# A change to a kernel

A Trainium2 kernel in Tile. Each change is traced through the code before it is run; then its result is given, and at the end why.

## The inputs

From the reference program:

~~~python
kernel_name = 'mk_conv_seq_d2_conv_nchw96_9faea7'
~~~

The reference program's inputs, by name, type and shape:

~~~text
x: float32 [32, 96, 56, 56]
L0_conv_w1: float32 [576, 96, 1, 1]
L0_conv_g1: float32 [576]
L0_conv_b1: float32 [576]
L0_conv_m1: float32 [576]
L0_conv_v1: float32 [576]
L0_conv_w2: float32 [576, 1, 3, 3]
L0_conv_g2: float32 [576]
L0_conv_b2: float32 [576]
L0_conv_m2: float32 [576]
L0_conv_v2: float32 [576]
L0_conv_se_w1: float32 [24, 576, 1, 1]
L0_conv_se_b1: float32 [24]
L0_conv_se_w2: float32 [576, 24, 1, 1]
L0_conv_se_b2: float32 [576]
L0_conv_w3: float32 [96, 576, 1, 1]
L0_conv_g3: float32 [96]
L0_conv_b3: float32 [96]
L0_conv_m3: float32 [96]
L0_conv_v3: float32 [96]
L1_conv_fdh_w: float32 [96, 1, 7, 1]
L1_conv_fdh_b: float32 [96]
L1_conv_fdw_w: float32 [96, 1, 1, 7]
L1_conv_fdw_b: float32 [96]
L1_conv_cp1_w: float32 [24, 288, 1, 1]
L1_conv_cp1_b: float32 [24]
L1_conv_cp2_w: float32 [96, 24, 1, 1]
L1_conv_cp2_b: float32 [96]
L1_conv_sdh_w: float32 [3, 1, 15, 1]
L1_conv_sdh_b: float32 [3]
L1_conv_sdw_w: float32 [3, 1, 1, 15]
L1_conv_sdw_b: float32 [3]
L1_conv_sr1_w: float32 [3, 1, 3, 3]
L1_conv_sr1_b: float32 [3]
L1_conv_sr2_w: float32 [1, 3, 1, 1]
L1_conv_sr2_b: float32 [1]
L1_conv_off_w: float32 [18, 101, 3, 3]
L1_conv_off_b: float32 [18]
L1_conv_dg1_w: float32 [50, 101, 3, 3]
L1_conv_dg1_b: float32 [50]
L1_conv_dg2_w: float32 [1, 50, 1, 1]
L1_conv_dg2_b: float32 [1]
L1_conv_base_w: float32 [96, 96, 3, 3]
L1_conv_base_b: float32 [96]
L1_conv_def_w: float32 [96, 96, 3, 3]
L1_conv_def_b: float32 [96]
L1_conv_bn_g: float32 [96]
L1_conv_bn_b: float32 [96]
~~~

## The kernel

This version passes the check below. Parts that the changes do not touch are left out, as marked.

~~~python
from contextlib import ExitStack
import concourse.bass as bass
import concourse.tile as tile
from concourse import mybir, bass_isa
from concourse._compat import with_exitstack
FP = mybir.dt.float32
I32 = mybir.dt.int32
AF = mybir.ActivationFunctionType
ALU = mybir.AluOpType
AX = mybir.AxisListType
PSUM = bass.MemoryType.PSUM
DRAM = bass.MemoryType.DRAM
MAGIC = 12582912.0
C, H, W = 96, 56, 56
HW = H * W
HID, RED = 576, 24
NCH = 5
RB = 8
NB = H // RB
NBW = RB * W
HP, WP = H + 2, W + 2
V = W // 2 + 1
UB = H // NB
CA = C + 5
CJ = CA + 3
NOFF, NTAP = 18, 9
TPE = 3, 1, 5
PD = 2
HY, WY = H + 2 * PD, W + 2 * PD
ER = 7
EW = ER * W
NBD = H // RB
BW = NBW
TS = 4
NTX = W // TS
NTH = NTX // 2
TP = TS * TS
GROUPS = ((0, 3),), ((3, 5), (5, 7))
REACH = PD
SB = TS + 2 * REACH
NS = SB * SB
KP = NTAP * TP
BC = 64
QC = 32
KA = 7
DMID = CA // 2
OFF0 = 64
MAUX = OFF0 + NOFF
MID = C // 4
PT = 2 * W
TQ = RB // 2
GP = 112
GT = BW // GP
NP = C // 2
NPB = 16
NE = 6
CG = 8
NG = C // 2 // CG
WX = 64
NQB = 8
KG = 3
AHEAD = 1
READY = 1
KS = 15
TAB = HP * WP
EPS = 1e-5
HH = H // 2
HB = HH * W
SPREAD = 0.45
UNITS = [(c, 0) for c in range(4)] + [(4, None)] + [(c, 1) for c in range(4)]
def fake_quant(nc, pool, w, parts, tag):
    flat = w if len(w.shape) == 2 else w.rearrange("p a b -> p (a b)")
    n = flat.shape[1]
    mx = pool.tile([parts, 1], FP, name=f"mx_{tag}")
    nc.vector.tensor_reduce(mx, flat, AX.X, ALU.max, apply_absolute_value=True)
    top = pool.tile([parts, 1], FP, name=f"top_{tag}")
    nc.gpsimd.partition_all_reduce(top, mx, parts, bass_isa.ReduceOp.absmax)
    r127 = 1.0 / 127.0
    q0 = pool.tile([parts, 1], FP, name=f"q0_{tag}")
    nc.vector.tensor_scalar(q0, top, r127, None, ALU.mult)
    rest = pool.tile([parts, 1], FP, name=f"rest_{tag}")
    nc.vector.scalar_tensor_tensor(rest, q0, -128.0, top, ALU.mult, ALU.add)
    nc.vector.tensor_tensor(rest, rest, q0, ALU.add)
    scale = pool.tile([parts, 1], FP, name=f"scale_{tag}")
    nc.vector.scalar_tensor_tensor(scale, rest, r127, q0, ALU.mult, ALU.add)
    inv = pool.tile([parts, 1], FP, name=f"inv_{tag}")
    nc.vector.reciprocal(inv, scale)
    q = pool.tile([parts, n], FP, name=f"q_{tag}")
# ... lines 89 to 92 left out
def bn_affine(nc, pool, g, b, m, v, tag):
    shape = list(g.shape)
    std = pool.tile(shape, FP, name=f"std_{tag}")
    nc.vector.tensor_scalar(std, v, EPS, None, ALU.add)
    nc.scalar.activation(std, std, AF.Sqrt)
    nc.vector.reciprocal(std, std)
    inv = pool.tile(shape, FP, name=f"bninv_{tag}")
    nc.vector.tensor_tensor(inv, g, std, ALU.mult)
    sh = pool.tile(shape, FP, name=f"bnsh_{tag}")
    nc.vector.tensor_tensor(sh, m, inv, ALU.mult)
    nc.vector.tensor_tensor(sh, b, sh, ALU.subtract)
    return inv, sh
def bank(p):
    return p["mm"].tile([128, 512], FP, name="mm")
def hidden_constants(tc, ctx, a, p):
    nc = tc.nc
    cp = ctx.enter_context(tc.tile_pool(name="l0c", bufs=1))
    w = p["w0"] = {}
    for name, shape in (("w1", [C, HID]), ("w2", [128, NCH, 9]), ("w3", [128, NCH, C])):
        w[name] = cp.tile(shape, FP, name=name)
        nc.sync.dma_start(w[name], a[name + "L"])
    for name in ("sew1", "seb1", "sew2", "seb2"):
        w[name] = cp.tile(list(a[name].shape), FP, name=name)
        nc.scalar.dma_start(w[name], a[name])
    for name, parts in (("w1", C), ("w2", 128), ("w3", 128)):
        with tc.tile_pool(name=f"fq{name}", bufs=1) as tp:
            fake_quant(nc, tp, w[name], parts, name)
    with tc.tile_pool(name="l0v", bufs=1) as tp:
        vec = tp.tile([128, 8, NCH], FP, name="vec")
        nc.scalar.dma_start(vec, a["hidvec"])
        vec3 = tp.tile([C, 4], FP, name="vec3")
        nc.scalar.dma_start(vec3, a["bn3"])
        for n, v in ((1, vec[:, :4]), (2, vec[:, 4:]), (3, vec3.unsqueeze(2))):
            inv, sh = bn_affine(nc, tp, v[:, 0], v[:, 1], v[:, 2], v[:, 3], n)
            for key, t in ((f"inv{n}", inv), (f"sh{n}", sh)):
                w[key] = cp.tile(list(t.shape), FP, name=key)
                nc.vector.tensor_copy(w[key], t)
    p["hp"] = [cp.tile([128, HH + 2, WP], FP, name=f"hp{i}") for i in range(2)]
# ... lines 131 to 133 left out
def expand(nc, p, xts, unit):
# ... lines 135 to 141 left out
    def piece(parts, row0, rows):
        pt = bank(p)
        for p0, hf in parts:
            r0 = row0 - 1 + hf
            nc.tensor.matmul(pt[p0 : p0 + w1.shape[1], : rows * W], w1, xts[hf][:, r0 * W : (r0 + rows) * W],
                             start=True, stop=True)
        lo = parts[0][0]
        hi = parts[-1][0] + w1.shape[1]
        nc.scalar.activation(h1[lo:hi, row0 : row0 + rows, 1 : 1 + W],
                             pt[lo:hi, : rows * W].rearrange("p (h w) -> p h w", h=rows), AF.Silu,
                             bias=sh[lo:hi], scale=inv[lo:hi])
    if half is None:
        nc.vector.memset(h1[:64, 0, :], 0.0)
        nc.vector.memset(h1[64:, HH + 1, :], 0.0)
# ... lines 156 to 167 left out
def diagonals(nc, p):
    v = p["vp"].tile([128, NTAP, NTH, 2, TP], FP, name="v")
    v = v.rearrange("p k t s n -> p (k t s n)")[:, : NCH * len(TPE) * 128].rearrange("p (c k m) -> p c k m", c=NCH, m=128)
    for ch in range(NCH):
        for i, k in enumerate(TPE):
            nc.scalar.mul(v[:, ch, i], p["w"]["ident"], p["w0"]["w2"][:, ch, k : k + 1])
    return v
def hidden(tc, p, x, xn, h2d, pooled, defer):
    nc = tc.nc
    w = p["w0"]
    def rows_of(x, half):
        xt = p["xt"].tile([C, (HH + 1) * W], FP, name="xt")
        r0 = half * (HH - 1)
        nc.sync.dma_start(xt, x[:, r0 : r0 + HH + 1].rearrange("c h w -> c (h w)"))
        return xt
    xts = p.pop("xts", None) or [rows_of(x, 0), rows_of(x, 1)]
    for _ in expand(nc, p, xts, UNITS[0]):
        yield
    def finish(u, acc):
        ch = UNITS[u][0]
        flat = acc.rearrange("p h w -> p (h w)")
        nc.scalar.activation(flat, flat, AF.Silu, bias=w["sh2"][:, ch : ch + 1], scale=w["inv2"][:, ch : ch + 1],
                             accum_out=pooled[:, u : u + 1])
        nc.scalar.dma_start(h2d[u], flat)
    before = None
    for u, (ch, half) in enumerate(UNITS):
        h1 = p["h1"]
        more = expand(nc, p, xts, UNITS[u + 1]) if u + 1 < len(UNITS) else iter(())
        if xn is not None and u in (5, 8):
            p.setdefault("xts", []).append(rows_of(xn, int(u == 8)))
        acc = p["acch"].tile([128, HH, W], FP, name="acch")
        rows_of_tap = lambda dy: (int(half == 0 and dy == 0), HH - int(half == 1 and dy == 2))
        diag = p.get("diag")
        taps = [k for k in (4, 0, 1, 2, 3, 5, 6, 7, 8) if diag is None or k not in TPE]
        parts = []
        if diag is not None:
            for r0 in range(0, HH, ER):
                pt = bank(p)[:, :EW].rearrange("p (h w) -> p h w", h=ER)
                for i, k in enumerate(TPE):
# ... lines 207 to 209 left out
                    nc.tensor.matmul(pt[:, lo - r0 : hi - r0], diag[:, ch, i], h1[:, dy + lo : dy + hi, dx : dx + W],
                                     start=(i == 0), stop=(i == len(TPE) - 1))
                parts.append((slice(r0, r0 + ER), pt))
            next(more, None)
            yield
        for n, k in enumerate(taps):
# ... lines 216 to 226 left out
            if n % 2:
                if n == 3 and before:
                    finish(u - 1, before)
                next(more, None)
                yield
        for _ in more:
            pass
        before = acc
    defer(lambda: finish(len(UNITS) - 1, before))
def sigmoid(nc, out, src, bias):
    nc.scalar.activation(out, src, AF.Tanh, bias=bias, scale=0.5)
    nc.vector.tensor_scalar(out, out, 0.5, 0.5, ALU.mult, ALU.add)
def squeeze(nc, p, pooled):
    w = p["w0"]
    p1 = p["acc"].tile([128, 512], FP, name="acc")
    for u, (ch, _) in enumerate(UNITS):
        nc.tensor.matmul(p1[:RED, 0:1], w["sew1"][:, ch], pooled[:, u : u + 1],
                         start=(u == 0), stop=(u == len(UNITS) - 1))
    s1 = p["sp"].tile([RED, 1], FP, name="s1")
# ... lines 246 to 249 left out
    s2 = p["sp"].tile([128, NCH], FP, name="s2")
# ... lines 251 to 253 left out
    w3s = p["w3s"].tile([128, NCH, C], FP, name="w3s")
# ... lines 255 to 257 left out
def project_loads(nc, p, h2d, q, half):
    u0, u1 = ((0, NCH - 1), (NCH - 1, len(UNITS)))[half]
    hq = p["hq"].tile([128, u1 - u0, EW], FP, name=f"hq{half}")
    nc.sync.dma_start(hq, h2d[u0:u1, :, q * EW : (q + 1) * EW].rearrange("u p n -> p u n"))
    return [(UNITS[u][0], hq[:, u - u0]) for u in range(u0, u1)]
def residual_load(nc, p, x, q):
    xr = p["xc"].tile([C, EW], FP, name="xc")
    nc.gpsimd.dma_start(xr, x[:, q * ER : (q + 1) * ER].rearrange("c h w -> c (h w)"))
    return xr
def project(nc, p, rows):
    w, w3s = p["w0"], p["w3scaled"]
    pts = []
    for half in range(2):
        pts.append(bank(p))
        mine = [(ch, hq) for ch, hq in rows[half] if ch < NCH - 1]
        for i, (ch, hq) in enumerate(mine):
# ... lines 274 to 276 left out
    (_, both), = [r for r in rows[1] if r[0] == NCH - 1]
# ... lines 278 to 281 left out
    for half in range(2):
        o = p["o"].tile([C, EW], FP, name="o")
        nc.scalar.activation(o, pts[half][:C, :EW], AF.Identity, bias=w["sh3"], scale=w["inv3"])
        outs.append(o)
    yield outs
def dft_mag(nc, p, src, gate=None):
    w = p["w"]
    hwc = src.rearrange("c (h w) -> h c w", h=H)
    s1 = p["s1p"].tile([2 * WX, NP, 2 * V], FP, name="s1")
    if gate is None:
        parts = p["sq"].tile([2 * WX, 2, NPB * V], FP, name="sq")[: 2 * H, :, : NG * W].rearrange("p k (g w) -> p k g w", g=NG)
    x2s = []
    def load(g):
        if g < NG:
            x2 = p["x2"][p["n_x2"] % len(p["x2"])]
            p["n_x2"] += 1
            for half in range(2):
                c0 = half * C // 2 + g * CG
                nc.sync.dma_start(x2[half * H : (half + 1) * H, :, :W], hwc[:, c0 : c0 + CG])
            x2s.append(x2)
    def weigh(g):
        if gate is not None and g < NG:
            nc.gpsimd.tensor_tensor(x2s[g][:, :, :W], x2s[g][:, :, :W], gate.unsqueeze(1).to_broadcast([2 * H, CG, W]), ALU.mult)
    def sums(g):
        sq = bank(p)[: 2 * H, : CG * W].rearrange("h (c w) -> h c w", c=CG)
        nc.scalar.activation(sq, x2s[g][:, :, :W], AF.Square)
        for k, t in enumerate((x2s[g][:, :, :W], sq)):
            nc.vector.tensor_reduce(parts[:, k, g], t.rearrange("h c w -> h w c"), AX.X, ALU.add)
    for g in range(3):
        load(g)
    for _ in range(2):
# ... lines 313 to 315 left out
    yield
    if gate is not None:
        yield
    for g in range(NG):
        pt = bank(p)
        for i in range(CG // 2):
            nc.tensor.matmul(pt[:, i * 4 * V : (i + 1) * 4 * V],
                             x2s[g][:, 2 * i : 2 * i + 2, :].rearrange("h c w -> h (c w)"), w["FU"],
                             start=True, stop=True)
        if gate is None:
            sums(g)
        weigh(g + 2)
# ... lines 328 to 331 left out
    if gate is None:
        p["sums"] = p["sp"].tile([2 * H, 2, W], FP, name="sums")
# ... lines 334 to 337 left out
    for q0 in range(0, NP // 2, NQB):
        sq = p["sq"].tile([2 * WX, 2, 2, n], FP, name="sq")
# ... lines 340 to 354 left out
def resized_spectrum(nc, p, mag, name, scale=None):
    m2 = p["sp"].tile([2 * WX, V], FP, name=f"m_{name}")
    if scale is not None:
        nc.vector.tensor_tensor(mag, mag, scale.unsqueeze(2).to_broadcast([2 * WX, NP, V]), ALU.mult)
    nc.vector.tensor_reduce(m2, mag.rearrange("p q u -> p u q"), AX.X, ALU.add)
    yield
    pf = p["acc"].tile([128, 512], FP, name="acc")
    nc.tensor.matmul(pf[:V, : 2 * W], m2, p["w"]["RT2"], start=True, stop=True)
    rs = p["sp"].tile([V, 2, W], FP, name=name)
    nc.scalar.copy(rs.rearrange("p m w -> p (m w)"), pf[:V, : 2 * W])
    p["resized"] = rs
    yield
def attend(tc, p, b, x, h2d, pooled, x1, given=False):
    nc = tc.nc
    w = p["w"]
    if not given:
        NQ = HH // ER
# ... lines 372 to 374 left out
        for _ in range(2):
            yield
        for q in range(NQ):
            at = q, q + NQ
            xrs = [residual_load(nc, p, x, k) for k in at]
            outs = project(nc, p, rows)
            next(outs)
            yield
            if q + 1 < NQ:
                first = project_loads(nc, p, h2d, q + 1, 0)
            yield
            os = next(outs)
            if q + 1 < NQ:
                rows = [first, project_loads(nc, p, h2d, q + 1, 1)]
# ... lines 389 to 396 left out
    s3 = p["sp"].tile([H, 2, W], FP, name="s3")
    pm = p["acc"].tile([128, 512], FP, name="acc")
# ... lines 399 to 404 left out
    mas = p["sp"].tile([2 * WX, 2, NP], FP, name="mas")
    edge = p["sp"].tile([2 * WX, NP, NE], FP, name="edge")
# ... lines 407 to 409 left out
    for m in range(2):
        we = p["sp"].tile([2 * WX, NP, NE], FP, name="we")
        nc.vector.tensor_tensor(we, edge, w["wa"][:, m], ALU.mult)
        nc.vector.tensor_reduce(mas[:, m], we, AX.X, ALU.add)
    qs = p["sp"].tile([2 * WX, 2, 3, NP], FP, name="qs")
# ... lines 415 to 418 left out
    pc = p["acc"].tile([128, 512], FP, name="acc")
    for k in range(3):
        nc.tensor.matmul(pc[:NP, 8 + 2 * k : 10 + 2 * k], qs[:, 0, k], w["two"], start=True, stop=True)
    g = p["sp"].tile([NP, 3, 2], FP, name="g")
# ... lines 423 to 427 left out
    c1 = p["sp"].tile([2 * MID, 1], FP, name="c1")
# ... lines 429 to 431 left out
    c2 = p["sp"].tile([2 * MID, 2 * WX], FP, name="c2")
    nc.vector.tensor_scalar(c2, w["twoT"], c1, None, ALU.mult)
    ca = p["ca"].tile([C, 1], FP, name="ca")
# ... lines 435 to 438 left out
    cx = p["sp"].tile([2 * WX, NP], FP, name="cx")
# ... lines 440 to 442 left out
    p1 = p["acc"].tile([128, 512], FP, name="acc")
    t1 = p["sp"].tile([W, 3, H], FP, name="t1")
# ... lines 445 to 453 left out
    p2 = p["acc"].tile([128, 512], FP, name="acc")
# ... lines 455 to 459 left out
    p3 = p["acc"].tile([128, 512], FP, name="acc")
    r = p["sp"].tile([H, 3, W], FP, name="r")
# ... lines 462 to 466 left out
    sa = p["sp"].tile([H, W], FP, name="sa")
    nc.vector.tensor_scalar(sa, r[:, 0], w["sr2_w"](0, H), None, ALU.mult)
    for m in (1, 2):
        nc.vector.scalar_tensor_tensor(sa, r[:, m], w["sr2_w"](m, H), sa, ALU.mult, ALU.add)
    p4 = p["acc"].tile([128, 512], FP, name="acc")
    nc.tensor.matmul(p4[: 2 * H, :W], w["dup"], sa, start=True, stop=True)
    sa = p["sp"].tile([2 * H, W], FP, name="sa2")
    sigmoid(nc, sa, p4[: 2 * H, :W], w["half"]("sr2_b", 2 * H))
    yield
    sad = p["dp"].tile([1, HW], FP, name="sad")
    nc.gpsimd.dma_start(sad.rearrange("o (h w) -> (o h) w", h=H), sa[:H])
    p["sa", b] = sad
    yield
    yield from dft_mag(nc, p, x1, sa)
    yield
    yield from resized_spectrum(nc, p, p["magnitude"], "fy", cx)
    fy = p["resized"]
    pz = p["acc"].tile([128, 512], FP, name="acc")
    for m in range(2):
        nc.tensor.matmul(pz[:H, H : H + W], w["rows2"][:, m], fy[:, m], start=(m == 0), stop=(m == 1))
    fq = p["sp"].tile([H, W], FP, name="fq")
    nc.scalar.copy(fq, pz[:H, H : H + W])
    yield
    fqd = p["dp"].tile([1, H, W], FP, name="fqd")
    nc.gpsimd.dma_start(fqd.rearrange("o h w -> (o h) w"), fq)
    p["fq", b] = fqd
def load_rows(nc, p, yp, b, x1, r0, r1):
    rows = yp[:C, PD + r0 : PD + r1, PD : PD + W]
    nc.sync.dma_start(rows, x1.rearrange("c (h w) -> c h w", h=H)[:, r0:r1])
    sab = p["q2"].tile([C, RB, W], FP, name="sab")[:, : r1 - r0]
    nc.gpsimd.dma_start(sab, p["sa", b].rearrange("o (h w) -> o h w", h=H)[:, r0:r1].to_broadcast([C, r1 - r0, W]))
    return rows, sab
def attend_rows(nc, p, b, rows, sab):
    nc.vector.scalar_tensor_tensor(rows, rows, p["ca", b], sab, ALU.mult, ALU.mult)
def load_freq(nc, p, yp, b, r0, r1):
    nc.sync.dma_start(yp[CA - 1 : CA, PD + r0 : PD + r1, PD : PD + W], p["fq", b][:, r0:r1])
def conv3(nc, out, weights, yp, channels, j):
    view = out.rearrange("p (h w) -> p h w", h=RB)
    for k in range(NTAP):
        dy, dx = divmod(k, 3)
        r0 = j * RB + dy + PD - 1
        nc.tensor.matmul(view, weights[:, k], yp[:channels, r0 : r0 + RB, dx + PD - 1 : dx + PD - 1 + W],
                         start=(k == 0), stop=(k == NTAP - 1))
def aux_conv(nc, p, yp, j):
    w = p["w"]
    pa = bank(p)
    conv3(nc, pa[:MAUX, :BW], w["aux"], yp, CA, j)
    hid = p["hid"].tile([DMID, BW], FP, name="hid")
    nc.scalar.activation(hid, pa[:DMID, :BW], AF.Relu, bias=w["dg1b"])
    return hid, pa[OFF0 : OFF0 + NOFF, :BW]
def joint_conv(nc, p, yp, j, hid):
    w = p["w"]
    pa = bank(p)
    conv3(nc, pa[:, :BW], w["joint"], yp, CJ, j)
    nc.scalar.activation(hid, pa[:DMID, :BW], AF.Relu, bias=w["dg1b"][:DMID])
    yb = p["yb"].tile([C, BW], FP, name="yb")
    yield yb, pa[OFF0 : OFF0 + NOFF, :BW]
    nc.scalar.activation(yb[BC:], pa[OFF0 + QC :, :BW], AF.Identity, bias=w["cv"]("base_b")[BC:])
    pb = bank(p)
    for k in range(NTAP):
        dy, dx = divmod(k, 3)
        r0 = j * RB + dy + PD - 1
        nc.tensor.matmul(pb[k % 2 * BC : (k % 2 + 1) * BC, :BW].rearrange("p (h w) -> p h w", h=RB), w["base"][:, k],
                         yp[:C, r0 : r0 + RB, dx + PD - 1 : dx + PD - 1 + W], start=(k < 2), stop=(k > NTAP - 3))
    yield
    nc.scalar.activation(yb[:BC], pb[:BC, :BW], AF.Identity, bias=w["cv"]("base_b")[:BC])
    yield
    nc.vector.tensor_tensor(yb[:BC], yb[:BC], pb[BC:, :BW], ALU.add)
def offsets(nc, p, yp, j, top, hid, ybs, hds):
    w = p["w"]
    joint = joint_conv(nc, p, yp, j, hid)
    yb, pa = next(joint)
    ybs.append(yb)
    at = p["off"].tile([NOFF, NTX, 2, TP], FP, name="at")
    for s in range(2):
        nc.vector.tensor_copy(at[:, :, s].rearrange("o t (r c) -> o t r c", r=TS),
                              pa[:, s * BW // 2 : (s + 1) * BW // 2].rearrange("o (r t c) -> o t r c", r=TS, t=NTX))
    yield
    od = p["dp"].tile([NTX, 2, NOFF, TP], FP, name="od")
    nc.gpsimd.dma_start(od.rearrange("t s o p -> o (t s) p"), at.rearrange("o t s p -> o (t s) p"))
    yield
    next(joint)
    yield
    next(joint)
    yield
    next(joint, None)
    nc.vector.tensor_reduce(top, at.rearrange("o t s p -> o (t s p)"), AX.X, ALU.max, apply_absolute_value=True)
    for _ in range(4):
        yield
    ht = p["ht"].tile([SB * NTX, 4, KP], FP, name="ht")
    src = od.rearrange("t s o p -> t (s o p)").unsqueeze(0).to_broadcast([SB, NTX, 4 * KP])
    nc.sync.dma_start(ht.rearrange("q n k -> q (n k)"), src)
    for _ in range(6):
        yield
    p["tc"].keep_in_program_order(nc.scalar.activation(ht, ht, AF.Abs, bias=w["blk"]))
    nc.scalar.activation(ht, ht, AF.Relu, bias=w["one"], scale=-1.0)
    yield
    hd = p["dp"].tile([4, SB, NTX, KP], FP, name="hd")
    nc.scalar.dma_start(hd.rearrange("x i t n -> (i t) x n"), ht)
    hds.append(hd)
def weights_load(nc, p, hd, h):
    src = hd.rearrange("n i t k -> n i (t k)")[:, :, h * NTH * KP : (h + 1) * NTH * KP]
    wc = p["wc"].tile([2 * NS, NTH * KP], FP, name="wc")
    wr = p["wr"].tile([2 * NS, NTH * KP], FP, name="wr")
    for s in range(2):
        ps = slice(s * NS, (s + 1) * NS)
        nc.sync.dma_start(wc[ps], src[2 * s].unsqueeze(0).to_broadcast([SB, SB, NTH * KP]))
        nc.sync.dma_start(wr[ps], src[2 * s + 1].unsqueeze(1).to_broadcast([SB, SB, NTH * KP]))
    return wc, wr
def weights(nc, wc, wr):
    nc.vector.tensor_tensor(wc, wc, wr, ALU.mult)
    return wc
def block_channels(nc, p, yp, j, h):
    yt = p["yt"].tile([2 * NS, NTH, C], FP, name="yt")
    yb = p["ybl"].tile([C, NTH, 2, SB, SB], FP, name="ybl")
    src = yp[:C, j * RB : j * RB + SB, h * NTH * TS : h * NTH * TS + SB]
    for s in range(2):
        blocks = bass.AP(src.tensor, src.offset + s * TS * WY, [src.ap[0], [TS, NTH], [WY, SB], [1, SB]])
        nc.gpsimd.tensor_copy(yb[:, :, s], blocks)
    for lo, hi in ((0, 4), (4, NTH)):
        pt = bank(p)
        for t in range(lo, hi):
            nc.tensor.transpose(pt[:, (t - lo) * C : (t - lo + 1) * C], yb[:, t].rearrange("c s r x -> c (s r x)"),
                                p["w"]["ident"][:C, :C])
        nc.scalar.copy(yt[:, lo:hi].rearrange("p t c -> p (t c)"), pt[:, : (hi - lo) * C])
    return yt
def sample_tiles(nc, p, yt, s, v, group):
    pts = [(bank(p), bank(p)) for _ in group]
    for (lo, hi), pt in zip(group, pts):
        for t in range(lo, hi):
            for k in range(2):
                ps = slice(k * NS, (k + 1) * NS)
                nc.tensor.matmul(pt[k][:C, (t - lo) * KP : (t - lo + 1) * KP], yt[ps, t], s[ps, t * KP : (t + 1) * KP],
                                 start=True, stop=True)
    for (lo, hi), pt in zip(group, pts):
        for k in range(2):
            nc.scalar.copy(v[:C, :, lo:hi, k].rearrange("c k t p -> c t k p"),
                           pt[k][:C, : (hi - lo) * KP].rearrange("c (t k p) -> c t k p", t=hi - lo, k=NTAP))
def pack(nc, v):
    for i in range(3):
        nc.scalar.copy(v[C:, 1 + 2 * i : 3 + 2 * i], v[i * QC : (i + 1) * QC, KA:])
def deform(nc, p, pd, v, h):
    out = pd[:C, :BW].rearrange("c (q w) -> c q w", q=RB)[:, :, h * W // 2 : (h + 1) * W // 2]
    for k in range(KA):
        ks = slice(0, 128 if k else C)
        nc.tensor.matmul(out.rearrange("c q (t x) -> c t q x", x=TS), p["w"]["def"][ks, k],
                         v[ks, k].rearrange("c t s (r x) -> c t (s r) x", r=TS),
                         start=(k == 0), stop=(k == KA - 1))
def gate_of(nc, p, hid):
    pg = bank(p)
    nc.tensor.matmul(pg[:C, :BW], p["w"]["dg2"], hid, start=True, stop=True)
    return gate_from(nc, p, pg)
def gate_from(nc, p, pg):
    gate = p["q1"].tile([C, BW], FP, name="gate")
    nc.scalar.activation(gate, pg[:C, :BW], AF.Tanh, bias=p["w"]["half"]("dg2_b", C), scale=0.5)
    return gate
def gates_of(nc, p, hid):
    pgs = bank(p), bank(p)
    for i, pg in enumerate(pgs):
        ps = slice(i * NS, i * NS + DMID)
        nc.tensor.matmul(pg[:C, :BW], p["w"]["dg2p"][ps], hid[ps], start=True, stop=True)
    return [gate_from(nc, p, pg) for pg in pgs]
def base_conv(nc, p, j, yp):
    pb = bank(p)
    conv3(nc, pb[:C, :BW], p["w"]["base"], yp, C, j)
    yb = p["q1"].tile([C, BW], FP, name="yb")
    nc.scalar.activation(yb, pb[:C, :BW], AF.Identity, bias=p["w"]["cv"]("base_b"))
    return yb
def combine(nc, p, j, pd, yb, gate, st):
    z = p["q2"].tile([C, BW], FP, name="z")
    nc.vector.scalar_tensor_tensor(z, pd[:C, :BW], p["w"]["cv"]("def_b"), yb, ALU.add, ALU.subtract)
    nc.vector.scalar_tensor_tensor(z, gate, 1.0, z, ALU.add, ALU.mult)
    nc.vector.scalar_tensor_tensor(z, z, 0.5, yb, ALU.mult, ALU.add)
    nc.vector.bn_stats(st[:, j], z)
    return z
def constants(tc, ctx, a, p, gather=False):
    nc = tc.nc
    cp = ctx.enter_context(tc.tile_pool(name="l1c", bufs=1))
    w = p["w"] = {}
    p["cp"] = cp
    def load(name, key=None, bcast=None):
        src = a[name]
        shape = list(src.shape)
        if bcast:
            shape[0] = bcast
            src = src.to_broadcast(shape)
        t = cp.tile(shape, FP, name=f"c_{name}")
        nc.scalar.dma_start(t, src)
        w[key or name] = t
        return t
    load("ident")
    load("halves2")
    w["fold"], w["dup"] = w["halves2"][:, :H], w["halves2"][:H]
    for name in ("FU", "GV", "RT2", "two", "rows2"):
        load(name)
    if gather:
        load("baseW", "base")
        load("auxW", "aux")
    else:
        load("base0W", "base")
        load("jointW", "joint")
    load("defW" if gather else "def7", "def")
    load("cp1")
    for name in ("cp2", "cp2X", "twoT"):
        load(name)
    load("cp2bX")
    load("dg1b")
    load("blk")
    if gather:
        load("grid")
# ... lines 677 to 684 left out
    hv = cp.tile([2 * H, 3], FP, name="halves")
# ... lines 686 to 690 left out
    w["dg2"] = cp.tile([DMID, C], FP, name="dg2r")
    nc.vector.tensor_copy(w["dg2"], dg2.to_broadcast([DMID, C]))
    if not gather:
        w["dg2p"] = cp.tile([2 * NS, C], FP, name="dg2p")
        for i in range(2):
            nc.sync.dma_start(w["dg2p"][i * NS : i * NS + DMID], w["dg2"])
    w["one"] = cp.tile([NTX * SB, 1], FP, name="one")
    nc.gpsimd.memset(w["one"], 1.0)
    w["eps6"] = cp.tile([128, 1], FP, name="eps6")
    nc.gpsimd.memset(w["eps6"], 1e-6)
    wa = cp.tile([2 * WX, 2, NP, NE], FP, name="wa")
    wb = cp.tile([2 * WX, 2, 3, NP], FP, name="wb")
    gb = cp.tile([C, 3], FP, name="gbias")
    with tc.tile_pool(name="l1w", bufs=1) as wp:
        def temp(name, bcast=None):
            src = a[name]
            shape = [bcast or src.shape[0]] + list(src.shape[1:])
            t = wp.tile(shape, FP, name=f"t_{name}")
            nc.scalar.dma_start(t, src.to_broadcast(shape) if bcast else src)
            return t
        ap, bp, fdh, fdw = temp("apad", 2 * WX), temp("bpad"), temp("fdhX"), temp("fdwX")
        ta = wp.tile([2 * WX, NP, NE], FP, name="ta")
        tb = wp.tile([2 * WX, 3, NP], FP, name="tb")
# ... lines 714 to 725 left out
        for k in range(3):
            j7 = wp.tile([C, 7], FP, name="j7")
# ... lines 728 to 730 left out
        pr = p["acc"].tile([128, 512], FP, name="acc")
        for k in range(3):
            nc.tensor.matmul(pr[: 2 * MID, 0:1], cpw[:, k], gb[:, k : k + 1], start=(k == 0), stop=(k == 2))
        w["cp1b"] = cp.tile([2 * MID, 1], FP, name="cp1bias")
        nc.vector.tensor_tensor(w["cp1b"], pr[: 2 * MID, 0:1], cb, ALU.add)
    w["wa"], w["wb"] = wa, wb
    thT = cp.tile([H, 3, H], FP, name="thT")
    twT = cp.tile([W, 3, W], FP, name="twT")
    tv = cp.tile([H, 3, 3, H], FP, name="tv")
    thM = cp.tile([V, H], FP, name="thM")
    with tc.tile_pool(name="l1b", bufs=1) as wp:
        shift, mirror = (wp.tile(list(a[k].shape), FP, name=k) for k in ("shift", "mirror"))
        nc.scalar.dma_start(shift, a["shift"])
        nc.scalar.dma_start(mirror, a["mirror"])
        def band(out, key, taps, of=shift, rows=H):
            for n, (i, s) in enumerate(taps):
                if n == 0:
                    nc.vector.tensor_scalar(out, of[:, s : s + H], w[key](i, rows), None, ALU.mult)
                else:
                    nc.vector.scalar_tensor_tensor(out, of[:, s : s + H], w[key](i, rows), out, ALU.mult, ALU.add)
# ... lines 751 to 757 left out
def padded(nc, p, a, images):
    cp = p["cp"]
    yps = [cp.tile([CJ, HY, WY], FP, name=f"yp{i}") for i in range(images)]
# ... lines 761 to 764 left out
    p["x2"], p["n_x2"] = [cp.tile([2 * H, CG, WX], FP, name=f"x2_{i}") for i in range(3)], 0
    for t in p["x2"]:
        nc.gpsimd.memset(t, 0.0)
    p["s4"] = [cp.tile([H, 3, WP], FP, name=f"s4_{i}") for i in range(2)]
    for t in p["s4"]:
        nc.gpsimd.memset(t, 0.0)
    return yps
def pools(tc, ctx, p, space, sizes):
    for name, bufs in sizes:
        kw = {"space": space} if space else {}
        p[name] = ctx.enter_context(tc.tile_pool(name=f"l1{name}", bufs=bufs, **kw))
def layers(tc, a, dp, x1d, zd, stats, far):
    nc = tc.nc
    B = x1d.shape[0]
    with ExitStack() as ctx:
        p = {"tc": tc, "dp": ctx.enter_context(tc.tile_pool(name="l1d", bufs=3, space=DRAM))}
# ... lines 781 to 784 left out
        top = p["cp"].tile([NOFF, NBD + 1], FP, name="top")
        nc.gpsimd.memset(top, 0.0)
        pools(tc, ctx, p, None, (("xt", 2), ("acch", 2), ("pl", 2), ("w3s", 1), ("hq", 1), ("o", 2),
                                 ("ca", 2), ("s1p", 1), ("xc", 2), ("sp", 1), ("sq", 1), ("q1", 3), ("q2", 2), ("hid", 2), ("yb", 4),
                                 ("off", 1), ("st", 2), ("ht", 1), ("wc", READY + AHEAD + 1), ("wr", AHEAD + 1), ("yt", 2), ("ybl", 1),
                                 ("vp", 2)))
        def first(b):
            if b >= B:
                return iter(())
            h2d = p["dp"].tile([len(UNITS), 128, HB], FP, name="h2d")
            pooled = p["pl"].tile([128, len(UNITS)], FP, name="pooled")
            held[b] = h2d, pooled
            return hidden(tc, p, a["x"][b], a["x"][b + 1] if b + 1 < B else None, h2d, pooled, lambda end: later.append((slot + 3, end)))
        def second(b):
            if b >= B:
                return iter(())
            h2d, pooled = held.pop(b)
            return attend(tc, p, b, a["x"][b], h2d, pooled, x1d[b])
        streams, later = [], []
        slot = 0
        def flush():
            while later:
                later.pop(0)[1]()
        held = {}
        count = lambda it: sum(1 for _ in it)
        p["diag"] = diagonals(nc, p)
        n_first = count(first(0))
        flush()
        n_second = n_ahead = 0
        ahead = first(1)
        due = 0.0
        def beside(steps):
            nonlocal due, n_ahead
            for _ in steps:
                due += SPREAD
                while n_ahead < due:
                    n_ahead += 1
                    next(ahead, None)
                yield
        for _ in beside(second(0)):
            n_second += 1
        slots = NBD * (NTX + 3)
        turn = NBD - 2
        def start(b, length):
            streams[:] = [[second(b + 1), 0, n_second, slot + 3, slot + length - 8],
                          [first(b + 2), 0, n_first, slot, slot + length]]
        def pump():
            nonlocal slot
            slot += 1
            for st in streams:
                due = st[2] * min(1.0, (slot - st[3]) / (st[4] - st[3]))
                while st[1] < due:
                    st[1] += 1
                    next(st[0], None)
            later.sort(key=lambda e: e[0])
            while later and later[0][0] <= slot:
                later.pop(0)[1]()
        def drain():
            for st in streams:
                for _ in st[0]:
                    pass
        filled = {}
        def refill(b, upto):
            upto = min(H, upto)
            r = filled.get(("y", b), 0)
            while ("sa", b) in p and r < upto:
                r1 = min(upto, r + RB)
                args = load_rows(nc, p, yp, b, x1d[b], r, r1)
                later.append((slot + 4, lambda args=args: attend_rows(nc, p, b, *args)))
                r = filled["y", b] = r1
            r = filled.get(("fq", b), 0)
            if ("fq", b) in p and r < upto:
                load_freq(nc, p, yp, b, r, upto)
                filled["fq", b] = upto
        def store(b, j, z):
            nc.gpsimd.dma_start(zd[b][:, j * BW : (j + 1) * BW], z)
        def join(n, pd, gate, st):
            b, j = bands[n]
            z = combine(nc, p, j, pd, ybs[n], gate, st)
            later.append((slot + 7, lambda: store(b, j, z)))
            if j == NBD - 1:
                nc.vector.bn_aggr(stats[:, b], st)
        def end_half(n, h, v, gate, st):
            if h == 0:
                pds[n] = p["pd"].tile([128, 512], FP, name="pd")
            deform(nc, p, pds[n], v, h)
            if h:
                pd = pds.pop(n)
                later.append((slot + 2, lambda: join(n, pd, gate, st)))
        ends, pds = [], {}
        def fill():
            for r in range(RB, H + 1, RB):
                refill(0, r)
                flush()
                yield
        for _ in beside(fill()):
            pass
        bands = [(b, j) for b in range(B) for j in range(NBD)]
        hids, gates, ybs, hds, ready = [], [], [], [], []
        def find(n):
            if n % 2 == 0:
                hids.append(p["hid"].tile([2 * NS, BW], FP, name="hid"))
            hid = hids[n // 2][n % 2 * NS : n % 2 * NS + DMID]
            return offsets(nc, p, yp, bands[n][1], top[:, n % NBD : n % NBD + 1], hid, ybs, hds)
        for n in range(2):
            for _ in beside(find(n)):
                pass
        for _ in ahead:
            pass
        flush()
        p.pop("diag")
        n_loads = 0
        loads = []
        def prepare(upto):
            nonlocal n_loads
            while n_loads < min(upto, 2 * len(hds)):
                n, m = divmod(n_loads, 2)
                loads.append(weights_load(nc, p, hds[n], m))
                n_loads += 1
        prepare(READY + AHEAD)
        for _ in range(READY):
            ready.append(weights(nc, *loads.pop(0)))
        yts = [block_channels(nc, p, yp, 0, 0)]
        start(0, turn * (NTX + 2))
        for n, (b, j) in enumerate(bands):
            if j == 0:
                st = p["st"].tile([C, NBD, 6], FP, name="st")
            if j == turn:
                drain()
                refill(b + 1, j * RB - PD)
                flush()
                start(b + 1, slots)
            more = find(n + 2) if n + 2 < len(bands) else iter(())
            next(more, None)
            for h in range(2):
                v = p["vp"].tile([128, NTAP, NTH, 2, TP], FP, name="v")
                prepare(2 * n + h + READY + AHEAD)
                s = ready.pop(0)
                yt = yts.pop(0)
                for i, group in enumerate(GROUPS):
                    sample_tiles(nc, p, yt, s, v, group)
                    for _ in range(group[0][0], group[-1][1]):
                        next(more, None)
                        pump()
                    if i == 0:
                        for end in ends:
                            end()
                        ends.clear()
                        if h == 1 and n + 1 < len(bands):
                            yts.append(block_channels(nc, p, yp, bands[n + 1][1], 0))
                        ready.extend(weights(nc, *ws) for ws in loads[:1])
                        del loads[:1]
                        if h == 0:
                            yts.append(block_channels(nc, p, yp, j, 1))
                pack(nc, v)
                if h == 0:
                    if n % 2 == 0:
                        gates.extend(gates_of(nc, p, hids[n // 2]))
                    gate = gates.pop(0)
                ends.append(lambda n=n, h=h, v=v, gate=gate, st=st: end_half(n, h, v, gate, st))
            for _ in more:
                pass
            pump()
            pump()
            pump()
            if b + 1 < B:
                refill(b + 1, (j + 1) * RB - PD if j < NBD - 1 else H)
            if j == NBD - 1:
                nc.vector.tensor_reduce(top[:, NBD:], top, AX.X, ALU.max)
        for end in ends:
            end()
        flush()
        every = p["cp"].tile([NOFF, 1], FP, name="every")
        nc.gpsimd.partition_all_reduce(every, top[:, NBD:], NOFF, bass_isa.ReduceOp.max)
        nc.vector.tensor_scalar(far, every, (SB - 1) / 2, None, ALU.is_gt)
def locate(nc, p, yp, j):
    w = p["w"]
    hid, pa = aux_conv(nc, p, yp, j)
    off = p["off"].tile([NOFF, BW], FP, name="off")
    nc.scalar.copy(off, pa)
    po = bank(p)
    for t in range(GT):
        nc.tensor.transpose(po[:GP, t * NOFF : (t + 1) * NOFF], off[:, t * GP : (t + 1) * GP],
                            w["ident"][:NOFF, :NOFF])
    px = p["ix"].tile([GP, GT, NTAP, 2], FP, name="px")
    nc.vector.tensor_tensor(
        px.rearrange("p t k x -> p t x k"), po[:GP, : GT * NOFF].rearrange("p (t x k) -> p t x k", t=GT, x=2),
        w["offb"].rearrange("p (x k) -> p x k", x=2).unsqueeze(1).to_broadcast([GP, GT, 2, NTAP]), ALU.add)
    nc.vector.tensor_tensor(
        px, px, w["grid"][:, j * GT : (j + 1) * GT].unsqueeze(2).to_broadcast([GP, GT, NTAP, 2]), ALU.add)
    pxf = px.rearrange("p t k x -> p (t k x)")
    nc.vector.tensor_scalar(pxf, pxf, -1.0, float(H), ALU.max, ALU.min)
    fl = p["ix"].tile([GP, GT * NTAP * 2], FP, name="fl")
    nc.vector.tensor_scalar(fl, pxf, MAGIC, MAGIC, ALU.add, ALU.subtract)
    up = p["ix"].tile([GP, GT * NTAP * 2], FP, name="up")
    nc.vector.tensor_tensor(up, fl, pxf, ALU.is_gt)
    nc.vector.tensor_tensor(fl, fl, up, ALU.subtract)
    wxy = p["ix"].tile([GP, GT * NTAP, 2, 2], FP, name="wxy")
    wf = wxy.rearrange("p n x f -> p (n x) f")
    nc.vector.tensor_tensor(wf[:, :, 1], pxf, fl, ALU.subtract)
    nc.vector.tensor_scalar(wf[:, :, 0], wf[:, :, 1], -1.0, 1.0, ALU.mult, ALU.add)
    wq = p["ix"].tile([GP, GT * NTAP, 2, 2], FP, name="wq")
    nc.vector.tensor_tensor(
        wq, wxy[:, :, 1, :].unsqueeze(3).to_broadcast([GP, GT * NTAP, 2, 2]),
        wxy[:, :, 0, :].unsqueeze(2).to_broadcast([GP, GT * NTAP, 2, 2]), ALU.mult)
    flv = fl.rearrange("p (n x) -> p n x", x=2)
    fi = p["ix"].tile([GP, GT * NTAP], FP, name="fi")
    nc.vector.scalar_tensor_tensor(fi, flv[:, :, 1], float(WP), flv[:, :, 0], ALU.mult, ALU.add)
    idx = p["ix"].tile([GP, GT * NTAP], I32, name="idx")
    nc.vector.tensor_scalar(idx, fi, float(WP + 1), None, ALU.add)
    return hid, wq, idx
def sample_table(nc, p, table, wq, idx, v, t):
    w = p["w"]
    sm = p["smp"].tile([GP, NTAP, C], FP, name="sm")
    for k0 in range(0, NTAP, KG):
        gt = p["gp"].tile([GP, KG, 4 * C], FP, name="gt")
        n0 = t * NTAP + k0
        for k in range(KG):
            nc.gpsimd.indirect_dma_start(
                out=gt[:, k, :], out_offset=None, in_=table,
                in_offset=bass.IndirectOffsetOnAxis(ap=idx[:, n0 + k : n0 + k + 1], axis=0))
        g4 = gt.rearrange("p k (f c) -> p (k f) c", f=4)
        wt = wq.rearrange("p n a f -> p (n a f)")[:, n0 * 4 : (n0 + KG) * 4]
        nc.vector.tensor_tensor(g4, g4, wt.unsqueeze(2).to_broadcast([GP, KG * 4, C]), ALU.mult)
        nc.vector.tensor_tensor(gt[:, :, : 2 * C], gt[:, :, : 2 * C], gt[:, :, 2 * C :], ALU.add)
        nc.vector.tensor_tensor(sm[:, k0 : k0 + KG], gt[:, :, :C], gt[:, :, C : 2 * C], ALU.add)
        pt = bank(p)
        for k in range(KG):
            nc.tensor.transpose(pt[:C, k * GP : (k + 1) * GP], sm[:, k0 + k], w["ident"][:GP, :GP])
        nc.scalar.copy(v[:, k0 : k0 + KG, t * GP : (t + 1) * GP],
                       pt[:C, : KG * GP].rearrange("c (k n) -> c k n", k=KG))
def attend_table(nc, p, yp, table, x1, q):
    cols = slice(q * NBW, (q + 1) * NBW)
    sab = p["q2"].tile([C, NBW], FP, name="sabq")
    nc.sync.dma_start(sab, p["sa", 0][:, cols].to_broadcast([C, NBW]))
    yq = p["xc"].tile([C, NBW], FP, name="xc")
    nc.sync.dma_start(yq, x1[:, cols])
    nc.vector.scalar_tensor_tensor(yq, yq, p["ca", 0], sab, ALU.mult, ALU.mult)
    nc.scalar.copy(yp[:C, PD + q * RB : PD + (q + 1) * RB, PD : PD + W], yq.rearrange("c (h w) -> c h w", h=RB))
    tab = table.rearrange("(r c) (k o) -> r c k o", r=HP, k=4)
    pt = bank(p)
    for t in range(TQ):
        nc.tensor.transpose(pt[:PT, t * C : (t + 1) * C], yq[:, t * PT : (t + 1) * PT], p["w"]["ident"][:C, :C])
    yt = p["q2"].tile([PT, TQ, C], FP, name="yt")
    nc.scalar.copy(yt.rearrange("p t c -> p (t c)"), pt[:PT, : TQ * C])
    for k in range(4):
        dr, dc = divmod(k, 2)
        for r2 in range(2):
            r0 = q * RB + r2 + 1 - dr
            nc.scalar.dma_start(
                tab[r0 : r0 + RB - 1 : 2, 1 - dc : 1 - dc + W, k, :].rearrange("t w c -> w t c"),
                yt[r2 * W : (r2 + 1) * W])
def gather_block(tc, a, dp, x1d, zd, stats):
    nc = tc.nc
    B = x1d.shape[0]
    sd = dp.tile([B, C, 2], FP, name="sd")
    with ExitStack() as ctx:
        p = {"dp": ctx.enter_context(tc.tile_pool(name="l1d", bufs=1, space=DRAM))}
# ... lines 1043 to 1045 left out
        table = dp.tile([TAB, 4 * C], FP, name="table")
        with tc.tile_pool(name="l1z", bufs=1) as zp:
            zt = zp.tile([116, TAB * C // 116], FP, name="zt")
# ... lines 1049 to 1054 left out
        with tc.For_i(0, B, 1) as b:
            st = p["sp"].tile([C, NBD, 6], FP, name="st")
            zo = p["dp"].tile([C, HW], FP, name="zo")
            xi = p["dp"].tile([C, HW], FP, name="xi")
# ... lines 1059 to 1064 left out
            for j in range(NBD):
                hid, wq, idx = locate(nc, p, yp, j)
                v = p["vp"].tile([C, NTAP, BW], FP, name="v")
# ... lines 1068 to 1074 left out
            mv = p["sp"].tile([C, 2], FP, name="mv")
# ... lines 1076 to 1079 left out
def normalise(tc, a, dp, x1s, zds, stats, out):
    nc = tc.nc
    NQ, QW = 3, HW // 4
    flat = lambda t: t.rearrange("c n -> (c n)").rearrange("(p m) -> p m", p=128)
    with tc.tile_pool(name="nc", bufs=1) as cp, tc.tile_pool(name="np", bufs=4) as tp:
        cv = cp.tile([C, len(CV)], FP, name="cv")
        nc.sync.dma_start(cv, a["cvec"])
        mv = cp.tile([C, 2], FP, name="mv")
        B = len(x1s)
        nc.vector.tensor_reduce(mv, stats.rearrange("c b s -> c s b"), AX.X, ALU.add)
        nc.vector.tensor_scalar(mv, mv, 1.0 / B, None, ALU.mult)
        apart = cp.tile([C, B], FP, name="apart")
        nc.vector.tensor_scalar(apart, stats[:, :, 0], mv[:, 0:1], None, ALU.subtract)
        spread = cp.tile([C, 1], FP, name="spread")
        nc.vector.scalar_tensor_tensor(apart, apart, 1.0 / B, apart, ALU.mult, ALU.mult, accum_out=spread)
        nc.vector.tensor_tensor(mv[:, 1:2], mv[:, 1:2], spread, ALU.add)
        col = lambda k: cv[:, CV.index(k) : CV.index(k) + 1]
        inv, sh = bn_affine(nc, cp, col("bn_g"), col("bn_b"), mv[:, 0:1], mv[:, 1:2], "z")
        four = cp.tile([C, 2, 4], FP, name="four")
        for k, v in enumerate((inv, sh)):
            nc.vector.tensor_copy(four[:, k], v.to_broadcast([C, 4]))
        fd = dp.tile([2, C, 4], FP, name="fd")
        nc.sync.dma_start(fd.rearrange("k c i -> c k i"), four)
        qv = cp.tile([128, 2, NQ], FP, name="qv")
        nc.sync.dma_start(qv, fd.rearrange("k c i -> k (c i)").rearrange("k (p j) -> p k j", p=128))
        for b in range(B):
            zt = tp.tile([128, NQ * QW], FP, name="zt")
            nc.sync.dma_start(zt, flat(zds[b]))
            xt = tp.tile([128, NQ * QW], FP, name="xt")
# ... lines 1109 to 1115 left out
CV = ("fdh_b", "fdw_b", "cp2_b", "base_b", "def_b", "bn_g", "bn_b")
SV = (("sdh_w", 45), ("sdw_w", 45), ("sr1_w", 27), ("sdh_b", 3), ("sdw_b", 3), ("sr1_b", 3), ("sr2_w", 3),
      ("sr2_b", 1), ("dg2_b", 1))
@with_exitstack
def body(ctx, tc, a, out):
    nc = tc.nc
    B = a["x"].shape[0]
    dp = ctx.enter_context(tc.tile_pool(name="dram", bufs=1, space=DRAM))
    x1d = dp.tile([B, C, HW], FP, name="x1d")
    zd = dp.tile([B, C, HW], FP, name="zd")
    keep = ctx.enter_context(tc.tile_pool(name="keep", bufs=1))
    stats = keep.tile([C, B, 2], FP, name="stats")
    far = keep.tile([NOFF, 1], I32, name="far")
# ... lines 1129 to 1134 left out
def _arrays(inp):
    import numpy as np
    f = np.float32
    def chunks(v):
        t = np.concatenate([v, v[HID - 64 :]])
        return np.ascontiguousarray(np.moveaxis(t.reshape((NCH, 128) + v.shape[1:]), 0, 1))
    l0 = {k[len("L0_conv_"):]: np.asarray(v) for k, v in inp.items() if k.startswith("L0_conv_")}
    A = {"x": np.ascontiguousarray(inp["x"])}
# ... lines 1143 to 1216 left out
    pairs = lambda v: np.repeat(v.reshape(C, 7)[order], WX, 0)
    A["fdhX"], A["fdwX"] = (np.ascontiguousarray(pairs(A.pop(k) if k == "fdh" else A[k])) for k in ("fdh", "fdw"))
    shift = np.zeros((H, H + KS - 1), f)
    shift[np.arange(H), np.arange(H) + KS // 2] = 1.0
# ... lines 1221 to 1223 left out
    RT = wt / wt.sum(0)
# ... lines 1225 to 1243 left out
    A["blk"] = (mid - np.arange(SB * NTX) // NTX).astype(f)[:, None]
    return A
def kernel(**inputs):
    import numpy as np
# ... lines 1248 to 1253 left out
    for name, v in arrays.items():
        feeds[f"in_{name}"] = v
        a[name] = nc.dram_tensor(f"in_{name}", v.shape, mybir.dt.from_np(v.dtype), kind="ExternalInput").ap()
    out = nc.dram_tensor("out_0", inputs["x"].shape, FP, kind="ExternalOutput").ap()
    with tile.TileContext(nc) as tc:
        body(tc, a, out)
    r = run(nc, [feeds], core_ids=[0])
    return r.results[0]["out_0"]
~~~

## The check

Each version is built for the chip and then run in the instruction-level simulator with its race detector on. The run must end, and the outputs must be finite and agree with the reference within bounds. A version can fail by a data race, a semaphore race, a deadlock, NaN or inf, wrong values, a read of memory that it has not written, or a refusal by the build. The simulator fills memory that was never written with NaN and refuses most reads of bytes that still belong to an earlier tile. Tile gives a tile its slot at its first write; tiles of one tag take their slots in the order in which the code first writes them, while other ready work may be reordered; a deadlock over slots is found when the kernel is built.

## Change 1, to the kernel above

~~~diff
--- before.py
+++ after.py
@@ -568,11 +568,13 @@
     src = hd.rearrange("n i t k -> n i (t k)")[:, :, h * NTH * KP : (h + 1) * NTH * KP]
     wc = p["wc"].tile([2 * NS, NTH * KP], FP, name="wc")
     wr = p["wr"].tile([2 * NS, NTH * KP], FP, name="wr")
+    yield wc, wr
     for s in range(2):
         ps = slice(s * NS, (s + 1) * NS)
         nc.sync.dma_start(wc[ps], src[2 * s].unsqueeze(0).to_broadcast([SB, SB, NTH * KP]))
+        yield
         nc.sync.dma_start(wr[ps], src[2 * s + 1].unsqueeze(1).to_broadcast([SB, SB, NTH * KP]))
-    return wc, wr
+        yield
 def weights(nc, wc, wr):
     nc.vector.tensor_tensor(wc, wc, wr, ALU.mult)
     return wc
@@ -894,14 +896,20 @@
         flush()
         p.pop("diag")
         n_loads = 0
-        loads = []
+        loads, spread = [], []
+        def spread_load(steps):
+            for _ in range(steps):
+                while spread and next(spread[0], spread) is spread:
+                    spread.pop(0)
         def prepare(upto):
             nonlocal n_loads
             while n_loads < min(upto, 2 * len(hds)):
                 n, m = divmod(n_loads, 2)
-                loads.append(weights_load(nc, p, hds[n], m))
+                spread.append(weights_load(nc, p, hds[n], m))
+                loads.append(next(spread[-1]))
                 n_loads += 1
         prepare(READY + AHEAD)
+        spread_load(8 * (READY + AHEAD))
         for _ in range(READY):
             ready.append(weights(nc, *loads.pop(0)))
         yts = [block_channels(nc, p, yp, 0, 0)]
@@ -924,6 +932,7 @@
                 for i, group in enumerate(GROUPS):
                     sample_tiles(nc, p, yt, s, v, group)
                     for _ in range(group[0][0], group[-1][1]):
+                        spread_load(1)
                         next(more, None)
                         pump()
                     if i == 0:
~~~

### Trace

1. The diff, hunk by hunk.
 - `weights_load`: becomes a generator. It yields `wc, wr` before any DMA, then yields after each of its four `nc.sync.dma_start` calls. It touches tags `wc` and `wr`, with tile shape [2 * NS, NTH * KP]. The `return` is gone.
 - Before the main loop: a list `spread` and a function `spread_load(steps)` are added. `prepare` now appends the generator to `spread` and the first yielded pair to `loads`. `spread_load(8 * (READY + AHEAD))` follows the first `prepare`.
 - Main loop: `spread_load(1)` goes at the head of each pump iteration.
 - No shape, pool size, PSUM bank or hand-written semaphore is altered.

2. Constants. TS = 4 and REACH = PD = 2, so SB = 8 and NS = 64, and each `wc` or `wr` tile has 128 partitions. W = 56 gives NTX = 14 and NTH = 7. KP = 9 * 16 = 144, so the free size is 1008 fp32. READY = 1 and AHEAD = 1. Pool `wc` has READY + AHEAD + 1 = 3 slots and `wr` has AHEAD + 1 = 2.

3. Does the generator protocol work? `loads.append(next(spread[-1]))` runs up to `yield wc, wr` and stores the pair. The next advance issues DMA 1, into `wc[0:64]`. The following ones issue DMA 2 into `wr[0:64]`, DMA 3 into `wc[64:128]` and DMA 4 into `wr[64:128]`. A fifth advance ends the generator.
 In `while spread and next(spread[0], spread) is spread: spread.pop(0)`, a bare yield returns None, which is not `spread`, so the while stops. Exhaustion returns the default `spread`, so the head is popped and the next generator is advanced in the same step. One step is therefore exactly one DMA as long as work is queued, and the sentinel is sound.

4. The prologue. `hds` has two entries after the two `find(n)` runs, since each ends with `hds.append(hd)`. `prepare(2)` runs while `n_loads < min(2, 4)`, making L0 and L1. `spread_load(16)` issues L0's four DMAs in steps 1 to 4. Step 5 pops L0 and issues L1's first DMA, steps 6 to 8 issue the rest, and step 9 pops L1. `spread` is then empty and both pairs are complete.
 `ready.append(weights(nc, *loads.pop(0)))` multiplies L0 with all 128 partitions of both tiles written. Left behind are `loads = [L1]` and `ready = [L0]`. This part closes.

5. First trip, n = 0 and h = 0. `prepare(2 * n + h + READY + AHEAD)` is `prepare(2)`, and n_loads is already 2, so nothing is added. `ready.pop(0)` gives L0. In group `((0, 3),)` the pump loop is `range(0, 3)`, so `spread_load(1)` runs three times on an empty list and does nothing. At `i == 0`, `ready.extend(weights(nc, *ws) for ws in loads[:1])` multiplies L1, which is complete. `loads` becomes empty. This trip closes too.

6. Second trip, n = 0 and h = 1. `prepare(3)` has min(3, 4) = 3, so one new load L2 is created (hds[1], half 0). Its tiles exist, but no DMA has been issued: `spread = [L2]` and `loads = [L2]`. `ready.pop(0)` gives L1.
 Question: how many of L2's four DMAs precede its multiply? The group is `((0, 3),)`, with `group[0][0]` = 0 and `group[-1][1]` = 3, so `spread_load(1)` runs three times. These issue `wc[0:64]`, `wr[0:64]` and `wc[64:128]`. After those trips the `i == 0` branch runs `weights(nc, *ws)` for `loads[:1]`, which is L2.

7. What that multiply reads: `nc.vector.tensor_tensor(wc, wc, wr, ALU.mult)` takes whole tiles, so it reads `wr[64:128]`, 64 partitions of 1008 elements. Does anything else write those bytes first? `next(more, None)` advances `offsets`, which touches `ht`, `hd`, `at` and `yb`. `pump()` advances `second` and `first` and runs `later`. Neither calls `spread_load` nor writes a `wr` tile. `spread_load` has only two call sites: the prologue, and the head of the pump iteration. The only writer of L2's `wr[64:128]` is DMA 4, and it is issued in the first iteration of the second group, `range(3, 7)`, after the multiply in program order.

8. Could Tile order DMA 4 ahead of the multiply? Tile derives its dependencies from the order in which the code writes accesses. Traced this way, the multiply reads first and DMA 4 writes later, a write after read on the same bytes. DMA 4 is therefore made to wait for the multiply. The order is fixed, so this is no race: the read comes first on every schedule.

9. What lies in those bytes? `wr` has two slots: L0 took one, L1 the other. L2's first write, DMA 2, takes a freed slot, L0's by order of use. The half not covered by DMA 2 still holds bytes written under L0's tile. The check states that the simulator refuses most reads of bytes that still belong to an earlier tile, and this read is one. Had the slot been fresh, the bytes would be NaN fill, equally never written by this tile.

10. Does it repeat? In the second group of that trip, step 1 issues L2's DMA 4 and step 2 pops L2. The third trip creates L3 from n = 1, half 1, and again three steps precede its multiply. Middle trips are the same. At the end `min(upto, 2 * len(hds))` caps at the last load and `loads[:1]` may be empty, which is harmless. Every load from L2 on is short by its last DMA.

11. Remaining places.
 - Slots: each `wr` tile is released after its multiply and DMA 4. DMA 4 waits for that multiply, and L3's first write comes later in program order. No cycle is seen.
 - The late DMA 4 writes a `wr` tile that nothing reads afterwards.
 - Source `hd`: captured as `hds[n]` at generator start, and L2's DMAs are still issued in the same trip. `hd` comes from the DRAM pool `dp` and `find(n + 2)` adds one per band; holding it a few steps longer adds no blocked first write.
 - Operands: the same DMAs, queue and shapes as before, so nothing new for the build.
 - The left-out lines of `hidden`, `attend` and others receive neither `spread` nor the `wr` tiles and do not bear on this.

12. Weighing. The certain fault is the multiply of L2 in the second trip, which reads `wr[64:128]` before DMA 4 has been issued, on every schedule. Wrong values would follow only if the simulator let the stale half through, since the sampling weights of the second block would use L0's rows; the read comes first. The forecast is a refused read of bytes this tile never wrote.

Verdict before the run: it reads memory that it has not written, or goes out of bounds (chance of passing: 3 in 100).

### Result

The version read memory that it had not written, or went out of bounds.

~~~text
RuntimeError: Attempt to read data for sbuf tensor wr_2136 (id: 231) accessed memory that's potentially conflicting with
  - wr_1979 (line 570, id: 209)
~~~

## Trying a fix

Steps 6 to 9 found this fault: `wr_2136` is the `wr` tile of a load created in the main loop, multiplied before its fourth DMA, and `wr_1979`, from line 570, is the earlier tile whose bytes remain in the unwritten half. All four DMAs must precede `weights`.

~~~diff
--- before.py
+++ after.py
@@ -933,5 +933,5 @@
                     sample_tiles(nc, p, yt, s, v, group)
                     for _ in range(group[0][0], group[-1][1]):
-                        spread_load(1)
+                        spread_load(2)
                         next(more, None)
                         pump()
~~~

The first group pumps three times, giving six steps against four DMAs. `prepare` adds at most one load per trip, so the DMAs go out two each in the first two pumps and the third removes the generator, all before `weights`. They stay spread between other work. `wc` and `wr` keep three and two slots, with releases earlier in program order than the reuse. The remaining risk is a slot cycle from the changed order on the sync queue, which seems small. Chance of passing: 94 in 100.

The patched version passed the check.

The run confirms that six steps before the multiply cover the four DMAs, and that the changed queue order brought no slot cycle or second fault in the check; the patched version was not run on a chip. The patch cures the fault. It gives up the pace of one DMA per pump: from L2 on, each load goes out in pairs in the first two pumps. By the code, draining the load before `ready.extend` would also serve.

## Why change 1 failed

The rule that decides the case comes from the check: most reads of bytes that still belong to an earlier tile are refused, and the multiply's read is one. A tile that takes over a used slot has content of its own only where it has been written, and `weights` reads both tiles whole. Before the change, `weights_load` issued all four DMAs before it returned, so no caller could hold a half-loaded pair.

A chip would be harmed too: the code places the last DMA after the multiply, so stale rows would enter the weights (not run).

The trace in hindsight. The forecast was right, and by the real cause. Steps 6 and 7 decided it, and they hold: three steps against four DMAs, with no other writer of the missing half. Step 9 named L0's slot by order of use; the message confirms an earlier `wr` tile but not which load it was. The patched version changes only the step count and passes, which bears out that count.

To carry over. When a load becomes a generator issued in steps, count the steps that run between its creation and its first reader against its DMAs on every trip of the steady loop, not only in the prologue that drains it.
